# A change to a kernel

A Trainium2 kernel in Tile for eight cores. Each change is traced through the code before it is run; then its result is given, and at the end why.

## The inputs

From the reference program:

~~~python
kernel_name = 'mk_prb_d1_jaxref_r4_4adf6a'
~~~

The reference program's inputs, by name, type and shape, before any split over the cores:

~~~text
L0_attn_x: bfloat16 [1, 2048, 512]
L0_attn_x_q: bfloat16 [1, 1, 512]
L0_attn_x_k: bfloat16 [1, 1, 512]
L0_attn_x_v: bfloat16 [1, 1, 512]
L0_attn_Wq: bfloat16 [512, 512]
L0_attn_Wk: bfloat16 [512, 512]
L0_attn_Wv: bfloat16 [512, 512]
L0_attn_emb0: bfloat16 [1, 1, 512]
L0_attn_emb1: bfloat16 [1, 1, 512]
L0_ffn_Wr: bfloat16 [64, 512]
L0_ffn_router_bias: bfloat16 [64]
L0_ffn_affinity: bfloat16 [64, 4]
L0_ffn_te_W1: bfloat16 [256, 512]
L0_ffn_te_b1: bfloat16 [256]
L0_ffn_te_W2: bfloat16 [4, 256]
L0_ffn_te_b2: bfloat16 [4]
L0_ffn_Wg: bfloat16 [64, 512, 128]
L0_ffn_Wu: bfloat16 [64, 512, 128]
L0_ffn_Wd: bfloat16 [64, 128, 512]
L0_ffn_Sg: bfloat16 [2, 512, 512]
L0_ffn_Su: bfloat16 [2, 512, 512]
L0_ffn_Sd: bfloat16 [2, 512, 512]
~~~

## The kernel

This version passes the check below. Parts that the changes do not touch are left out, as marked.

~~~python
import numpy as np
import ml_dtypes
import concourse.bass as bass
from concourse import mybir
from concourse.kernels.custom_comms.mesh import (
    tile_mesh_allgather_device,
    tile_mesh_alltoall_device,
)
BF = mybir.dt.bfloat16
F32 = mybir.dt.float32
I32 = mybir.dt.int32
U32 = mybir.dt.uint32
ALU = mybir.AluOpType
ACTF = mybir.ActivationFunctionType
AX = mybir.AxisListType
ALL = [list(range(8))]
NT = 20
NTS = 16
CAP = 288
NX = NT - 8
T = 2048
TH = 0.001
def input_shard_spec():
    return {"L0_attn_x": (None, ("core_a", "core_b", "hbm"), None)}
def kernel(tc, ins, outs):
# ... lines 26 to 31 left out
    rows = lambda a: np.tile(np.asarray(a, dtype=np.float64)[None, :], (128, 1))
# ... lines 33 to 45 left out
    def build(parts, dt):
        off, o = {}, 0
        for n, a in parts:
            off[n] = (o, a.shape[1])
            o += a.shape[1]
        return off, np.concatenate([a for _, a in parts], 1).astype(dt)
# ... lines 52 to 57 left out
    xn_own_d = nc.dram_tensor("xn_own_d", [256, 512], BF)
    ret_d = nc.dram_tensor("ret_d", [8 * CAP, 512], BF)
    xn_all_d = ret_d[0:T, :]
    rcv_d = nc.dram_tensor("rcv_d", [8 * CAP + 128, 512], BF)
    from contextlib import ExitStack
    with ExitStack() as st:
        cst = st.enter_context(tc.tile_pool(name="cst", bufs=1))
        wk = st.enter_context(tc.tile_pool(name="wk", bufs=2))
        ps = st.enter_context(tc.tile_pool(name="ps", bufs=1, space=bass.MemoryType.PSUM))
        def ps1(tag, shape, dt=F32):
            return ps.tile(list(shape), dt, tag=tag, bufs=2 if tag in "Sgy" else 1, name="ps" + tag)
        def psS(shape=(128, 512), dt=F32):
            return ps1("S", shape, dt)
        turn = [0]
        def psR(shape=(128, 512), dt=F32):
            turn[0] += 1
            return ps1("Sg"[turn[0] % 2], shape, dt)
        ET = mybir.EngineType
        with tc.manual_schedule():
            def after(dma, ev):
                tc.add_manual_dep(getattr(dma, "ins", dma), getattr(ev, "ins", ev).name, mybir.DependencyInfo(mybir.DependencyClass.Sync, mybir.DependencyReason.DATA), reason="keep the DMA rings short")
            cbt = cst.tile(list(cb.shape), BF, name="cbt")
            cft = cst.tile(list(cf.shape), F32, name="cft")
            B = lambda n: cbt[:, offb[n][0]:offb[n][0] + offb[n][1]]
            C = lambda n: cft[:, offf[n][0]:offf[n][0] + offf[n][1]]
            xo = cst.tile([128, 2, 512], BF, name="xo")
            Wr_n = cst.tile([64, 512], BF, name="Wr_n")
            te1_n = cst.tile([128, 2, 512], BF, name="te1_n")
            te2_n = cst.tile([4, 256], BF, name="te2_n")
            aff = cst.tile([128, 64, 4], BF, name="aff")
            b1 = cst.tile([128, 2], BF, name="b1")
            b2 = cst.tile([128, 4], BF, name="b2")
            rb = cst.tile([128, 64], BF, name="rb")
            bef = cst.tile([1, 1024], BF, name="bef")
            ownm = cst.tile([128, 16], F32, name="ownm")
            mix = cst.tile([128, 3, 4], BF, name="mix")
            wn = {c: cst.tile([128, 4, 512], BF, name="wn" + c) for c in "qkv"}
            def load_wn(c):
                return nc.sync.dma_start(out=wn[c][:], in_=ins["L0_attn_W" + c][:, :].rearrange("(o p) d -> p o d", p=128))
# ... lines 97 to 108 left out
            kbt = cst.tile([65, T], BF, name="kbt")
            qb = cst.tile([65, T], BF, name="qb")
            va = cst.tile([128, 16, 65], BF, name="va")
            zero = cst.tile([128, 512], BF, name="zero")
# ... lines 113 to 117 left out
            warm = cst.tile([1, 2], F32, name="warm")
            nc.gpsimd.memset(warm[:], 0.0)
            nc.scalar.activation(warm[:, 0:1], warm[:, 0:1], ACTF.Gelu)
            bs = cst.tile([128, 2, 6], F32, name="bs")
            mv = cst.tile([128, 2, 2], F32, name="mv")
# ... lines 123 to 126 left out
            rs = cst.tile([128, 2], F32, name="rs")
            ve = cst.tile([128, 2], F32, name="ve")
            nc.vector.tensor_scalar(ve[:], mv[:, :, 1], 1e-5, None, op0=ALU.add)
            mh = cst.tile([128, 2], F32, name="mh")
            nc.gpsimd.memset(mh[:], -0.5)
            nc.gpsimd.tensor_tensor(rs[:], ve[:], mh[:], op=ALU.pow)
            xn = cst.tile([128, 2, 512], BF, name="xn")
            for i in range(2):
                nc.vector.tensor_scalar(xn[:, i, :], xo[:, i, :], mv[:, i, 0:1], rs[:, i:i + 1], op0=ALU.subtract, op1=ALU.mult)
            xT = cst.tile([128, 4, 256], BF, name="xT")
# ... lines 137 to 144 left out
            WrT = cst.tile([128, 4, 64], BF, name="WrT")
            nc.vector.tensor_copy(WrT[:], pw[:])
            te1T = cst.tile([128, 4, 256], BF, name="te1T")
# ... lines 148 to 155 left out
            te2T = cst.tile([128, 2, 4], F32, name="te2T")
# ... lines 157 to 161 left out
            for k in range(4):
                nc.tensor.matmul(pm[:, 4 + k:5 + k], xn[:, 1, k * 128:(k + 1) * 128], identb[:, 127:128], start=True, stop=True)
            xms = cst.tile([128, 8], F32, name="xms")
            ev_xms = nc.vector.tensor_copy(xms[:], pm[:])
            xma = cst.tile([128, 8, 8], F32, name="xma")
# ... lines 167 to 172 left out
            emb = cst.tile([128, 2, 512], BF, name="emb")
            embh = cst.tile([128, 2, 64], BF, name="embh")
# ... lines 175 to 179 left out
            WgS = cst.tile([128, 2, 8, 4, 128], BF, name="WgS")
            WdS = cst.tile([128, 8, 512], BF, name="WdS")
            Sgu = cst.tile([128, 2, 2, 4, 512], BF, name="Sgu", tag="big0")
            Sg, Su = Sgu[:, 0], Sgu[:, 1]
            Sd = cst.tile([128, 2, 4, 512], BF, name="Sd")
            def load_w(w, h):
                nmn = ("Wg", "Wu")[w]
                return nc.sync.dma_start(out=WgS[:, w, h * 4:h * 4 + 4].rearrange("p e k f -> p e (k f)"), in_=ins["L0_ffn_" + nmn][bass.ds(pid * 8 + h * 4, 4), :, :].rearrange("e (p k) f -> p e (k f)", k=4))
            def load_d(h):
                return nc.sync.dma_start(out=WdS[:, h * 4:h * 4 + 4], in_=ins["L0_ffn_Wd"][bass.ds(pid * 8 + h * 4, 4), :, :].rearrange("e f d -> f e d"))
            def load_s(tl, nmn, i):
                return nc.sync.dma_start(out=tl[:, i], in_=ins["L0_ffn_" + nmn][i].rearrange("(k p) d -> p k d", p=128))
            tile_mesh_allgather_device(tc, xn_all_d, xn_own_d[:, :], replica_groups=ALL)
            xnT = cst.tile([128, 4, 257], BF, name="xnT")
# ... lines 194 to 198 left out
            mixf = cst.tile([128, 3, 4], F32, name="mixf")
            nc.vector.tensor_copy(mixf[:], mix[:])
            D = cst.tile([128, 4, 256], BF, name="D")
            inT = cst.tile([128, 3, 4, 256], BF, name="inT")
            def mixin(ci):
                for k in range(4):
                    nc.scalar.activation(inT[:, ci, k, :], D[:, k, :], ACTF.Copy, scale=mixf[:, ci, k:k + 1])
            def mixadd(ci):
                nc.vector.tensor_add(inT[:, ci, :, :], inT[:, ci, :, :], xnT[:, :, 1:257])
            wT = {c: cst.tile([128, 4, 512], BF, name=f"wT{c}") for c in "qkv"}
            def wtrans(c):
                for h in range(2):
                    ptw = psR((128, 2, 512), BF)
                    for k in range(2):
                        for o in range(4):
                            nc.tensor.transpose(ptw[:, k, o * 128:(o + 1) * 128], wn[c][:, o, (2 * h + k) * 128:(2 * h + k + 1) * 128], identb)
                    nc.scalar.copy(wT[c][:, 2 * h:2 * h + 2, :], ptw[:])
            pr = ps1("o", [128, 3, 64])
            for k in range(4):
                nc.tensor.matmul(pr[:, 2, :], B("ones"), WrT[:, k, :], start=(k == 0), stop=(k == 3))
# ... lines 219 to 221 left out
            cs = cst.tile([128, 64], F32, name="cs")
            nc.vector.tensor_copy(cs[:], pr[:, 2, :])
            Lraw = cst.tile([128, 2, 64], F32, name="Lraw")
            nm = cst.tile([128, 2], F32, name="nm")
            nc.vector.tensor_scalar(nm[:], mv[:, :, 0], -1.0, None, op0=ALU.mult)
            for i in range(2):
                tmp = wk.tile([128, 64], F32, name="tmpl")
                nc.vector.scalar_tensor_tensor(tmp[:], cs[:], nm[:, i:i + 1], pr[:, i, :], op0=ALU.mult, op1=ALU.add)
                nc.vector.tensor_scalar(Lraw[:, i, :], tmp[:], rs[:, i:i + 1], None, op0=ALU.mult)
            LBr = cst.tile([128, 2, 64], F32, name="LBr")
            bc2 = lambda ap: ap.unsqueeze(1).to_broadcast([128, 2, 64])
            nc.vector.tensor_tensor(LBr[:], Lraw[:], bc2(rb[:]), op=ALU.add)
            wtrans("q")
            xmT = cst.tile([128, 4], F32, name="xmT")
            nc.vector.tensor_reduce(out=xmT[:], in_=xma[:, :, 0:4].rearrange("p r k -> p k r"), axis=AX.X, op=ALU.add)
            xmh = cst.tile([128, 2, 4], BF, name="xmh")
            nc.vector.tensor_copy(xmh[:, 0, :], xmT[:])
            nc.vector.tensor_sub(xmh[:, 1, :], xmT[:], xmh[:, 0, :])
            prv = cst.tile([128, 4, 8], F32, name="prv")
            nc.vector.tensor_tensor(prv[:], xma[:, :, 4:8].rearrange("p r k -> p k r"), ownm[:, 8:16].unsqueeze(1).to_broadcast([128, 4, 8]), op=ALU.mult)
            with nc.allow_low_precision("one nonzero term"):
                nc.vector.tensor_reduce(out=xnT[:, :, 0], in_=prv[:], axis=AX.X, op=ALU.add)
            nc.vector.tensor_sub(D[:], xnT[:, :, 0:256], xnT[:, :, 1:257])
            ph = ps1("t", [128, 2])
            for o in range(2):
                for k in range(4):
                    for w in range(2):
                        nc.tensor.matmul(ph[:, o:o + 1], te1T[:, k, o * 128:(o + 1) * 128], xmh[:, w, k:k + 1], start=(k == 0 and w == 0), stop=(k == 3 and w == 1))
            h1 = cst.tile([128, 2, 128], F32, name="h1")
            for o in range(2):
                nc.scalar.activation(h1[:, o, :], ph[:, o:o + 1].to_broadcast([128, 128]), ACTF.Gelu, bias=b1[:, o:o + 1], scale=1.0 / T)
            pz = ps1("t", [128, 4])
            for o in range(2):
                nc.tensor.matmul(pz[:], h1[:, o, :], te2T[:, o, :], start=(o == 0), stop=(o == 1))
            nc.scalar.activation(warm[:, 1:2], warm[:, 1:2], ACTF.Exp)
            z = cst.tile([128, 4], F32, name="z")
            ev_z = nc.vector.tensor_add(z[:], pz[:], b2[:])
            zm = cst.tile([128, 4], F32, name="zm")
            nc.vector.tensor_reduce(out=zm[:, 0:1], in_=z[:], axis=AX.X, op=ALU.max, negate=True)
            nc.scalar.activation(z[:], z[:], ACTF.Exp, bias=zm[:, 0:1], accum_out=zm[:, 1:2])
            mixin(0)
# ... lines 263 to 265 left out
            dom = cst.tile([128, 64], F32, name="dom")
# ... lines 267 to 269 left out
            qks = cst.tile([128, 8, 256], BF, name="qks")
            qks4 = qks[:].rearrange("p (m two) t -> p two m t", two=2)
            def qk(ci, c, hs=None):
                for h in (range(2) if hs is None else hs):
                    pq = psR((128, 2, 256))
                    for m in range(2):
                        for k in range(4):
                            nc.tensor.matmul(pq[:, m, :], wT[c][:, k, (2 * h + m) * 128:(2 * h + m + 1) * 128], inT[:, ci, k, :], start=(k == 0), stop=(k == 3))
                    for two in range(2):
                        nc.scalar.copy(qks4[ci * 64:(ci + 1) * 64, two, 2 * h:2 * h + 2], pq[two * 64:(two + 1) * 64])
            LB = cst.tile([128, 2, 64], F32, name="LB")
            nc.vector.tensor_tensor(LB[:], LBr[:], bc2(dom[:]), op=ALU.add)
            v8 = cst.tile([128, 2, 8], F32, name="v8")
            rep = cst.tile([128, 2, 64], F32, name="rep")
            for i in range(2):
                nc.vector.max(v8[:, i, :], LB[:, i, :])
            nc.vector.memset(v8[:, :, 4:8], 3.0e38)
            for i in range(2):
                nc.vector.match_replace(out=rep[:, i, :], in_to_replace=v8[:, i, :], in_values=LB[:, i, :], imm_value=-3.0e38)
            M = cst.tile([128, 2, 64], BF, name="M")
            nc.vector.tensor_tensor(M[:], LB[:], rep[:], op=ALU.is_gt)
            pk = ps1("y", [128, 3, 64])
            for i in range(2):
                nc.tensor.matmul(pk[:, 0, :], B("ones"), M[:, i, :], start=(i == 0), stop=(i == 1))
            cown = cst.tile([1, 64], BF, name="cown")
            nc.scalar.copy(cown[:], pk[0:1, 0, :])
            mixadd(0)
            embm = cst.tile([128, 512], F32, name="embm")
            base = cst.tile([128, 2, 512], F32, name="base")
            cnt = cst.tile([1, 8, 64], BF, name="cnt")
# ... lines 300 to 302 left out
            for i in range(2):
                nc.gpsimd.tensor_tensor(base[:, i, :], embm[:], xo[:, i, :], op=ALU.add)
            nc.tensor.matmul(pk[:, 1, :], B("ustr"), M[:, 0, :], start=True, stop=True)
            nc.tensor.matmul(pk[:, 2, :], B("ones"), M[:, 0, :], start=True, stop=False)
            nc.tensor.matmul(pk[:, 2, :], B("ustr"), M[:, 1, :], start=False, stop=True)
            wtrans("k")
            pb = ps1("t", [128, 2, 64])
            inc = cst.tile([128, 2, 64], BF, name="inc")
            Mf = M[:].rearrange("p i e -> p (i e)")
            incf = inc[:].rearrange("p i e -> p (i e)")
            nc.vector.tensor_tensor_scan(incf, B("rm64"), Mf, 0.0, op0=ALU.mult, op1=ALU.add)
            rk = cst.tile([128, 3, 64], F32, name="rk")
# ... lines 315 to 323 left out
            A = cst.tile([128, 8, 256], BF, name="A", tag="te1T")
            tile_mesh_alltoall_device(tc, A[:], qks[:], "R p S t -> S p R t", replica_groups=ALL)
            loc = cst.tile([128, 64], F32, name="loc")
            nc.vector.tensor_tensor_scan(loc[:], B("rm8"), rk[:, 0, :], 0.0, op0=ALU.mult, op1=ALU.add)
            nc.vector.tensor_sub(loc[:], loc[:], rk[:, 0, :])
            Qp = cst.tile([128, 2, 64], F32, name="Qp")
            nc.vector.tensor_tensor(Qp[:], rk[:, 1:3, :], bc2(loc[:]), op=ALU.add)
            nc.vector.tensor_scalar(Qp[:], Qp[:], 511.0, -256.0, op0=ALU.min, op1=ALU.add)
            def pick(dst, src):
                for i in range(2):
                    for j in range(4):
                        junk = wk.tile([128, 64], F32, name="junk", bufs=4)
                        nc.vector.scalar_tensor_tensor(junk[:], inc[:, i, :], float(j + 1), src[:, i, :], op0=ALU.is_equal, op1=ALU.mult, accum_out=dst[:, i * 4 + j:i * 4 + j + 1])
            w8 = lambda n, dt=F32: cst.tile([128, 8], dt, name=n)
            nti = cst.tile([128, 2, 64], I32, name="nti")
# ... lines 339 to 341 left out
            ntx = cst.tile([128, 64], F32, name="ntx")
            nc.vector.tensor_scalar(ntx[:], nti[:, 1, :], -1.0, 0.0, op0=ALU.add, op1=ALU.max)
            gr = cst.tile([128, 2, 64], F32, name="gr")
            nc.vector.tensor_tensor(gr[:], rk[:, 1:3, :], bc2(pb[:, 0, :]), op=ALU.add)
            Xi = cst.tile([128, 64], F32, name="Xi")
            nc.vector.tensor_tensor_scan(Xi[:], B("rm8"), ntx[:], 0.0, op0=ALU.mult, op1=ALU.add)
            dd = cst.tile([128, 64], F32, name="dd")
# ... lines 349 to 351 left out
            tt = cst.tile([128, 2, 64], F32, name="tt")
# ... lines 353 to 361 left out
            pji = cst.tile([128, 5, 8], I32, name="pji")
# ... lines 363 to 367 left out
            hl = cst.tile([128, 4, 8], F32, name="hl")
# ... lines 369 to 375 left out
            hb = cst.tile([128, 4, 8], BF, name="hb")
# ... lines 377 to 379 left out
            shg = cst.tile([128, 8, 256], BF, name="shg", tag="wTk")
            shu = cst.tile([128, 8, 2, 256], BF, name="shu")
            def shared_in(m):
                pg = psR((128, 2, 256))
                for w, tl in ((0, Sg), (1, Su)):
                    for k in range(4):
                        nc.tensor.matmul(pg[:, w, :], tl[:, m // 4, k, (m % 4) * 128:(m % 4 + 1) * 128], xnT[:, k, 1:257], start=(k == 0), stop=(k == 3))
                nc.scalar.activation(shg[:, m, :], pg[:, 0, :], ACTF.Tanh, scale=0.5)
                nc.scalar.copy(shu[:, m], pg[:])
            after(load_w(1, 0), ev_hl)
            oh0 = cst.tile([128, 8, 128], BF, name="oh0", tag="xn")
            oh = cst.tile([128, 2, 8, 128], BF, name="oh")
            hoh = cst.tile([128, 8, 8 * NT], BF, name="hoh", tag="bef")
            ptb = ps1("o", [128, 2, 8 * NT])
            b8 = lambda ap, n: ap.unsqueeze(2).to_broadcast([128, 8, n])
            nc.vector.tensor_tensor(oh0[:], B("iota128").unsqueeze(1).to_broadcast([128, 8, 128]), b8(hb[:, 1, :], 128), op=ALU.is_equal)
            for c in range(8):
# ... lines 397 to 400 left out
            Xo = cst.tile([128, 8, 8], F32, name="Xo")
            nc.vector.tensor_tensor(Xo[:], Xi[:].rearrange("p (c e) -> p e c", c=8), ownm[:, 0:8].unsqueeze(1).to_broadcast([128, 8, 8]), op=ALU.mult)
            Xow = w8("Xow")
            nc.vector.tensor_reduce(out=Xow[:], in_=Xo[:], axis=AX.X, op=ALU.add)
            tec = cst.tile([128, NX, 8], F32, name="tec")
            nc.vector.tensor_tensor(tec[:], C("iotx").unsqueeze(2).to_broadcast([128, NX, 8]), Xow[:].unsqueeze(1).to_broadcast([128, NX, 8]), op=ALU.is_ge)
            shared_in(0)
            for w in range(2):
                for c in range(8):
                    nc.tensor.matmul(ptb[:, w, :], oh[:, w, c, :], hoh[:, c, :], start=(c == 0), stop=(c == 7))
            wtrans("v")
            tb = cst.tile([128, 8, 2, NT], BF, name="tb")
            ev_tb = nc.vector.tensor_copy(tb[:].rearrange("p s w n -> p w s n"), ptb[:].rearrange("p w (s n) -> p w s n", s=8))
            rt = cst.tile([128, 8, 2, NT], BF, name="rt")
            tile_mesh_alltoall_device(tc, rt[:].rearrange("p r v n -> p r (v n)"), tb[:].rearrange("p s v n -> p s (v n)"), "R p S f -> S p R f", replica_groups=ALL)
            Af = A[:].rearrange("p r t -> p (r t)")
            hold = cst.tile([128, T], BF, name="hold", tag="wnq")
            up = cst.tile([128, T], BF, name="up", tag="wnk")
# ... lines 419 to 421 left out
            wn_ = lambda n, dt=F32: cst.tile([128, NT], dt, name=n)
            nz = cst.tile([128, 8, NT], F32, name="nz")
            ev_nz = nc.vector.scalar_tensor_tensor(nz[:], rt[:, :, 0, :], 0.0, C("src256").unsqueeze(2).to_broadcast([128, 8, NT]), op0=ALU.not_equal, op1=ALU.mult)
            so, s1, s2, ab = wn_("so"), wn_("s1"), wn_("s2"), wn_("ab")
            nc.vector.tensor_reduce(out=so[:], in_=nz[:].rearrange("p r n -> p n r"), axis=AX.X, op=ALU.add)
            nc.vector.tensor_reduce(out=s1[:], in_=rt[:, :, 0, :].rearrange("p r n -> p n r"), axis=AX.X, op=ALU.add)
            nc.vector.scalar_tensor_tensor(ab[:], s1[:], -1.0, s1[:], op0=ALU.mult, op1=ALU.max)
            nc.vector.tensor_scalar(ab[:], ab[:], -1.0, 0.0, op0=ALU.add, op1=ALU.max)
            gidx, sidx = wn_("gidx", I32), wn_("sidx", I32)
            ev_g = nc.vector.tensor_tensor(gidx[:], ab[:], so[:], op=ALU.add)
            after(load_d(0), ev_tb)
# ... lines 433 to 435 left out
            vs = cst.tile([128, 2, 512], BF, name="vs", tag="xT")
# ... lines 437 to 441 left out
            for m in range(1, 4):
                shared_in(m)
            xgs = []
            for s in range(NTS):
                xg = cst.tile([128, 512], BF, name=f"xg{s}")
                ev = nc.gpsimd.indirect_dma_start(out=xg[:], out_offset=None, in_=ret_d[:, :], in_offset=bass.IndirectOffsetOnAxis(ap=gidx[:, s:s + 1], axis=0))
                xgs.append(xg)
                if s == 7:
# ... lines 450 to 452 left out
                if s in (11, 13):
                    after(load_s(Sd, "Sd", s == 13), ev)
            bits = cst.tile([128, T], BF, name="bits", tag="oh")
            for s in range(NTS, NT):
                xgs.append(cst.tile([128, 512], BF, name=f"xg{s}"))
            nc.vector.tensor_tensor_scan(bits[:], up[:], hold[:], -0.5, op0=ALU.max, op1=ALU.min)
            tef = cst.tile([128, NX], F32, name="tef")
            nc.vector.tensor_reduce(out=tef[:], in_=tec[:], axis=AX.X, op=ALU.add)
            xti = cst.tile([1, 1], I32, name="xti")
            nc.vector.tensor_scalar(xti[:], Xow[0:1, 7:8], float(NTS - 8), None, op0=ALU.is_gt)
            tei = cst.tile([128, NX], I32, name="tei")
            nc.vector.tensor_scalar(tei[:], tef[:], 7.0, None, op0=ALU.min)
            nc.vector.tensor_reduce(out=s2[:], in_=rt[:, :, 1, :].rearrange("p r n -> p n r"), axis=AX.X, op=ALU.add)
            nc.vector.scalar_tensor_tensor(s2[:], so[:], CAP / 256.0, s2[:], op0=ALU.mult, op1=ALU.add)
            neg_ = wn_("neg_")
# ... lines 468 to 473 left out
            def fT(s0, eng):
                pair = (s0, s0 + 1)
                ptx = ps1("t", [128, 2, 4, 128], BF)
                for b, s in enumerate(pair):
                    xgk = xgs[s][:].rearrange("s (p k) -> s k p", k=4)
                    for k in range(4):
                        nc.tensor.transpose(ptx[:, b, k, :], xgk[:, k, :], identb)
                xgT = [wk.tile([128, 4, 128], BF, name=f"xgT{b}", bufs=2) for b in range(2)]
                eng(xgT[0][:], ptx[:, 0])
                eng(xgT[1][:], ptx[:, 1])
                fst[s0] = xgT
            def fG(s0):
                pair = (s0, s0 + 1)
                xgT = fst[s0]
                pg = ps1("g", [128, 2, 2, 128])
                wdv = {}
                for b, s in enumerate(pair):
                    if s < 8:
                        wgv = lambda w, k: WgS[:, w, s, k, :]
                        wdv[s] = WdS[:, s, :]
                    else:
                        ev = xev[s - 8]
                        wgv = lambda w, k: WgS[:, w, bass.ds(ev, 1), k, :].rearrange("p a f -> p (a f)")
                        wdv[s] = WdS[:, bass.ds(ev, 1), :].rearrange("p a d -> p (a d)")
                    for w in range(2):
                        for k in range(4):
                            nc.tensor.matmul(pg[:, w, b, :], wgv(w, k), xgT[b][:, k, :], start=(k == 0), stop=(k == 3))
                th = wk.tile([128, 2, 128], F32, name="the", bufs=3)
                nc.scalar.activation(th[:], pg[:, 0], ACTF.Tanh, scale=0.5)
                fst[s0] = (pg, th, wdv)
            def fH(s0):
                pg, th, wdv = fst[s0]
                nc.vector.scalar_tensor_tensor(th[:], th[:], 1.0, pg[:, 0], op0=ALU.add, op1=ALU.mult)
                hT = wk.tile([128, 2, 128], BF, name="hT", bufs=3)
                nc.vector.tensor_tensor(hT[:], th[:], pg[:, 1], op=ALU.mult)
                fst[s0] = (hT, wdv)
            def fY(s0, eng):
                pair = (s0, s0 + 1)
                hT, wdv = fst[s0]
                py = [ps1("y", [128, 512]) for b in range(2)]
                ye = [wk.tile([128, 512], BF, name=f"ye{b}", bufs=3) for b in range(2)]
                for b, s in enumerate(pair):
                    nc.tensor.matmul(py[b][:], hT[:, b, :], wdv[s], start=True, stop=True)
                for b, s in enumerate(pair):
                    (nc.scalar.copy if b else eng)(ye[b][:], py[b][:])
                fst[s0] = ye
            def fS(s0):
                ye = fst[s0]
                for b, s in enumerate((s0, s0 + 1)):
                    ins_ = nc.gpsimd.indirect_dma_start(out=ret_d[:, :], out_offset=bass.IndirectOffsetOnAxis(ap=sidx[:, s:s + 1], axis=0), in_=ye[b][:], in_offset=None, bounds_check=8 * CAP - 1, oob_is_err=False)
                    ins_ = getattr(ins_, "ins", ins_)
                    if s:
                        tc.declare_no_dep(ins_, group="ret", reason="the slots of different tiles return to different rows")
                    tc.add_to_no_dep_group("ret", ins_)
            qt = qb[:].rearrange("p (g b i q) -> p g b i q", g=2, b=4, i=2)
            atts = [cst.tile([128, 8, 64], BF, name=f"att{i}") for i in range(2)]
            def score(i, g, jt):
                b0 = max(0, -((8 * g + i - jt) // 2))
                w = 512 - b0 * 128
                diag = 8 * g + 2 * b0 + i == jt
                pS = psR() if i else psS()
                nc.tensor.matmul(pS[:, 0:w], kbt[:, jt * 128:(jt + 1) * 128], qt[:, g, b0:4, i, :], start=True, stop=not diag)
                if diag:
                    nc.tensor.matmul(pS[:, 0:128], identb, B("neg"), start=False, stop=True)
                Pt = wk.tile([128, 512], BF, name="Pt", bufs=5)
                nc.scalar.activation(Pt[:, 0:w], pS[:, 0:w], ACTF.Exp, scale=4.0)
                return Pt, b0 * 128, w
            def value(i, g, jt, po, sc):
                Pt, lo, w = sc
                nc.tensor.matmul(po[:, lo:512], va[:, jt, :], Pt[:, 0:w], start=(jt == 0), stop=(jt == 8 * g + 6 + i))
            def norm_a(po):
                oT = wk.tile([65, 512], BF, name="oT")
                nc.vector.tensor_copy(oT[:], po[:])
                return oT
            def norm_b(i, g, oT):
                pot = psS((128, 4, 66), BF)
                for b in range(4):
                    nc.tensor.transpose(pot[:, b, 0:65], oT[:, b * 128:(b + 1) * 128], identb[0:65, 0:65])
                rd = wk.tile([128, 4], F32, name="rd")
                nc.vector.reciprocal(rd[:], pot[:, :, 64])
                nc.vector.tensor_scalar(rd[:], rd[:], 0.5, None, op0=ALU.mult)
                for b in range(4):
                    nc.vector.scalar_tensor_tensor(atts[i][:, g * 4 + b, :], pot[:, b, 0:64], rd[:, b:b + 1], dE[:], op0=ALU.mult, op1=ALU.mult)
            def attention(i):
                pend, tail = [], []
                for _ in range(1):
                    for g in range(2):
                        po = ps1("o", [65, 512])
                        for jt in range(8 * g + 7 + i):
                            pend.append((i, g, jt, po, score(i, g, jt)))
                            if len(pend) > 3:
                                v = pend.pop(0)
                                value(*v)
                                if tail and v[2] >= 1:
                                    norm_b(*tail.pop())
                                if v[2] == 8 * v[1] + 6 + v[0]:
                                    tail.append((v[0], v[1], norm_a(v[3])))
                            yield
                while pend:
                    v = pend.pop(0)
                    value(*v)
                if tail:
                    norm_b(*tail.pop())
                norm_b(i, 1, norm_a(po))
                yield
            units = [attention(i) for i in range(2)]
            def att_(n, i=0):
                for _ in range(n):
                    next(units[i], None)
            V_ = nc.vector.tensor_copy
            A_ = nc.scalar.copy
            xv = nc.values_load(xti[0:1, 0:1], engines=[ET.Pool], min_val=0, max_val=1)
            with tc.If(xv > 0):
                for s in range(NTS, NT):
                    nc.gpsimd.indirect_dma_start(out=xgs[s][:], out_offset=None, in_=ret_d[:, :], in_offset=bass.IndirectOffsetOnAxis(ap=gidx[:, s:s + 1], axis=0))
            hsT = cst.tile([128, 8, 256], BF, name="hsT", tag="wTq")
            def shared_h(m):
                nc.vector.scalar_tensor_tensor(hsT[:, m:m + 2, :], shg[:, m:m + 2, :], 1.0, shu[:, m:m + 2, 0, :], op0=ALU.add, op1=ALU.mult)
                nc.vector.tensor_tensor(hsT[:, m:m + 2, :], hsT[:, m:m + 2, :], shu[:, m:m + 2, 1, :], op=ALU.mult)
            fT(0, A_)
            nc.vector.tensor_copy(qb[0:64, :], bits[0:64, :])
            fG(0)
            fT(2, A_)
            fH(0)
            nc.vector.tensor_copy(kbt[0:64, :], bits[64:128, :])
            dE = cst.tile([128, 64], F32, name="dE")
            nc.vector.tensor_tensor(dE[:], embh[:, 1, :], embh[:, 0, :], op=ALU.subtract)
            am = cst.tile([128, 6], F32, name="am")
            def bits_max(q):
                nc.vector.tensor_reduce(out=am[:, 2 + q:3 + q], in_=bits[:, q * 512:(q + 1) * 512], axis=AX.X, op=ALU.max, apply_absolute_value=True)
            hm = cst.tile([128, 2, 8], I32, name="hm")
            ovf = w8("ovf")
            def ovf_bits():
                nc.vector.tensor_scalar(hm[:, 0, :], pji[:, 1, :], 63, None, op0=ALU.bitwise_and)
                nc.vector.tensor_scalar(hm[:, 1, :], pji[:, 1, :], 6, None, op0=ALU.arith_shift_right)
                nc.vector.tensor_scalar(ovf[:], hm[:, 0, :], float(NT), None, op0=ALU.is_ge)
                nc.vector.tensor_tensor(ovf[:], ovf[:], ovq[:], op=ALU.max)
                nc.vector.tensor_scalar(ovf[:], ovf[:], 1.0, None, op0=ALU.min)
            L = cst.tile([128, 2, 64], F32, name="L")
            nmx = cst.tile([128, 2, 4], F32, name="nmx")
            E = cst.tile([128, 2, 64], F32, name="E")
            sE = cst.tile([128, 2, 64], F32, name="sE")
            wj = w8("wj")
            def weights_a():
                nc.vector.tensor_tensor(L[:], Lraw[:], bc2(dom[:]), op=ALU.add)
                nc.vector.tensor_reduce(out=nmx[:, :, 0], in_=L[:], axis=AX.X, op=ALU.max, negate=True)
                for i in range(2):
                    nc.scalar.activation(E[:, i, :], L[:, i, :], ACTF.Exp, bias=nmx[:, i, 0:1], accum_out=nmx[:, i, 1:2])
                    nc.vector.scalar_tensor_tensor(sE[:, i, :], E[:, i, :], 1.0, M[:, i, :], op0=ALU.mult, op1=ALU.mult, accum_out=nmx[:, i, 2:3])
            bad = cst.tile([128, 3], BF, name="bad")
            def bad_a():
                nc.vector.tensor_reduce(out=am[:, 0:1], in_=ovf[:], axis=AX.X, op=ALU.max)
                nc.vector.tensor_reduce(out=am[:, 1:2], in_=am[:, 2:6], axis=AX.X, op=ALU.max)
                nc.vector.tensor_scalar(am[:, 1:2], am[:, 1:2], 0.5, 1.0, op0=ALU.is_le, op1=ALU.subtract)
                nc.vector.tensor_copy(bad[:, 0:1], am[:, 0:1])
                nc.vector.tensor_scalar(bad[:, 1:2], am[:, 1:2], -1.0, None, op0=ALU.mult)
                nc.vector.tensor_scalar(bad[:, 2:3], Xow[:, 7:8], float(NTS - 8), None, op0=ALU.is_gt)
            badi = cst.tile([1, 4], I32, name="badi")
            def bad_b():
                pbad = ps1("t", [1, 3])
                nc.tensor.matmul(pbad[:], B("ones")[:, 0:1], bad[:], start=True, stop=True)
                nc.vector.tensor_scalar(badi[:, 0:3], pbad[:], 0.0, None, op0=ALU.is_gt)
                with nc.allow_low_precision("flags"):
                    nc.vector.tensor_reduce(out=badi[:, 3:4], in_=pbad[:, 0:2], axis=AX.X, op=ALU.max)
            nov, rrow = w8("nov"), w8("rrow")
            rri = w8("rri", I32)
            dg = cst.tile([128, 8, 128], BF, name="dg", tag="xn")
            def weights_c():
                nc.vector.scalar_tensor_tensor(nmx[:, :, 3], nmx[:, :, 1], 1e-8, nmx[:, :, 2], op0=ALU.mult, op1=ALU.add)
                nc.vector.reciprocal(nmx[:, :, 3], nmx[:, :, 3])
                nc.vector.tensor_scalar(nmx[:, :, 3], nmx[:, :, 3], 0.5, None, op0=ALU.mult)
                nc.vector.scalar_tensor_tensor(rrow[:], hm[:, 1, :], float(CAP), hl[:, 2, :], op0=ALU.mult, op1=ALU.add)
                nc.vector.tensor_scalar(rrow[:], rrow[:], 256.0, None, op0=ALU.add)
                nc.vector.tensor_scalar(nov[:], ovf[:], -1.0, 1.0, op0=ALU.mult, op1=ALU.add)
                for i in range(2):
                    nc.vector.scalar_tensor_tensor(wj[:, i * 4:i * 4 + 4], wj[:, i * 4:i * 4 + 4], nmx[:, i, 3:4], nov[:, i * 4:i * 4 + 4], op0=ALU.mult, op1=ALU.mult)
                nc.vector.scalar_tensor_tensor(rrow[:], ovf[:], 16384.0, rrow[:], op0=ALU.mult, op1=ALU.add)
                nc.vector.tensor_scalar(rri[:], rrow[:], 8.0 * CAP, None, op0=ALU.min)
            def diag_w():
                for c in range(8):
                    nc.vector.tensor_scalar(dg[:, c, :], identb, wj[:, c:c + 1], None, op0=ALU.mult)
            def weights_b(i):
                for j in range(4):
                    junk = wk.tile([128, 64], F32, name="junk", bufs=4)
                    nc.vector.scalar_tensor_tensor(junk[:], inc[:, i, :], float(j + 1), sE[:, i, :], op0=ALU.is_equal, op1=ALU.mult, accum_out=wj[:, i * 4 + j:i * 4 + j + 1])
            ex = {
                0: lambda: ovf_bits(),
                1: lambda: (bits_max(0), shared_h(0)),
                2: lambda: (bits_max(1), shared_h(2)),
                3: lambda: (bits_max(2), weights_a()),
                4: lambda: (bits_max(3), weights_b(0)),
                5: lambda: (weights_b(1), bad_a()),
                6: lambda: (bad_b(), shared_h(4)),
                7: lambda: weights_c(),
            }
            _, xev = nc.values_load_multi_w_load_instructions(tei[0:1, 0:NTS - 8], engines=[ET.PE], min_val=0, max_val=7, skip_runtime_bounds_check_because="tei counts the experts already passed, at least 0, and is clamped to 7")
            for k in range(8):
                s0 = 2 * k
                if k < 6:
                    fT(s0 + 4, V_)
                att_(1)
                if k < 7:
                    ex[k]()
                if k < 7:
                    fG(s0 + 2)
                if k in (1, 3, 5, 7):
                    shared_in(4 + k // 2)
                else:
                    att_(1)
                fY(s0, V_)
                fS(s0)
                if k < 7:
                    fH(s0 + 2)
                att_(1)
            FIVE = [ET.PE, ET.Activation, ET.DVE, ET.SP, ET.Pool]
            weights_c()
            bt = nc.values_load(badi[0:1, 2:3], engines=FIVE, min_val=0, max_val=1)
            with tc.If(bt > 0):
                _, xe2 = nc.values_load_multi_w_load_instructions(tei[0:1, NTS - 8:NX], engines=[ET.PE], min_val=0, max_val=7, skip_runtime_bounds_check_because="tei counts the experts already passed, at least 0, and is clamped to 7")
                xev = list(xev) + list(xe2)
                for s in range(NTS, NT, 2):
                    fT(s, V_)
                    fG(s)
                    fH(s)
                    fY(s, V_)
                    fS(s)
            att_(100)
            pys = {}
            def shared_mm(i):
                py = pys[i] = ps1("t", [128, 512])
                for m in range(8):
                    nc.tensor.matmul(py[:], hsT[:, m, i * 128:(i + 1) * 128], Sd[:, m // 4, m % 4, :], start=(m == 0), stop=(m == 7))
            def shared_add(i):
                nc.vector.scalar_tensor_tensor(base[:, i, :], pys[i][:], 0.5, base[:, i, :], op0=ALU.mult, op1=ALU.add)
            shared_h(6)
            bv = nc.values_load(badi[0:1, 3:4], engines=FIVE, min_val=0, max_val=128)
            with tc.If(bv > 0):
                bq = nc.values_load(badi[0:1, 1:2], engines=FIVE, min_val=0, max_val=1)
                with tc.If(bq > 0):
                    wm = cst.tile([128, 2, 4096], BF, name="wm", tag="big0")
                    mx = cst.tile([128, 4], F32, name="mx")
                    ml = cst.tile([128, 65], BF, name="ml")
# ... lines 716 to 721 left out
                    pS = psS()
                    nc.tensor.matmul(pS[:, 0:128], B("neg"), identb, start=True, stop=True)
                    nc.vector.tensor_copy(wm[:, 0, 1920:2048], pS[:, 0:128])
                    with tc.For_i(0, 16) as ft_:
                        for c in range(4):
                            pS = psS()
                            nc.tensor.matmul(pS[:], qb[0:64, bass.ds(ft_ * 128, 128)], kbt[0:64, c * 512:c * 512 + 512], start=True, stop=False)
                            nc.tensor.matmul(pS[:], identb, wm[:, 0, bass.ds((15 - ft_) * 128 + c * 512, 512)], start=False, stop=True)
                            nc.vector.tensor_reduce(out=mx[:, c:c + 1], in_=pS[:], axis=AX.X, op=ALU.max)
                        nc.vector.tensor_reduce(out=ml[:, 64:65], in_=mx[:], axis=AX.X, op=ALU.max, negate=True)
                        pS = psS()
                        nc.tensor.matmul(pS[0:65, 0:128], ml[:], identb, start=True, stop=True)
                        nc.vector.tensor_copy(qb[64:65, bass.ds(ft_ * 128, 128)], pS[64:65, 0:128])
                    pof = [ps1(n, [65, 512]) for n in "ot"]
                    for g in range(2):
                        nc.tensor.matmul(pof[g][:], va[:, 0, :], zero[:], start=True, stop=False)
                    with tc.For_i(0, 15) as fj:
                        for g in range(2):
                            pS = psS()
                            nc.tensor.matmul(pS[:], kbt[:, bass.ds(fj * 128, 128)], qt[:, g, :, 0, :], start=True, stop=False)
                            nc.tensor.matmul(pS[:], identb, wm[:, 1, bass.ds((8 * g + 15 - fj) * 128, 1024)].rearrange("p (b two q) -> p b two q", two=2, q=128)[:, :, 0, :], start=False, stop=True)
                            Pt = wk.tile([128, 512], BF, name="Pt", bufs=5)
                            nc.scalar.activation(Pt[:], pS[:], ACTF.Exp, scale=4.0)
                            nc.tensor.matmul(pof[g][:], va[:, bass.ds(fj, 1), :].rearrange("p a f -> p (a f)"), Pt[:], start=False, stop=False)
                    for g in range(2):
                        nc.tensor.matmul(pof[g][:], va[:, 0, :], zero[:], start=False, stop=True)
                        norm_b(0, g, norm_a(pof[g]))
                bo = nc.values_load(badi[0:1, 0:1], engines=FIVE, min_val=0, max_val=1)
                with tc.If(bo > 0):
                    fbt = cst.tile([128, 1792], BF, name="fbt", tag="wnq")
# ... lines 752 to 754 left out
                    fL = cst.tile([128, 2, 64], F32, name="fL")
                    fE = cst.tile([128, 2, 64], F32, name="fE")
                    fn = cst.tile([128, 2, 4], F32, name="fn")
                    fo = cst.tile([128, 2, 64], F32, name="fo")
                    nc.vector.tensor_tensor(fL[:], Lraw[:], bc2(dom[:]), op=ALU.add)
                    nc.vector.tensor_reduce(out=fn[:, :, 0], in_=fL[:], axis=AX.X, op=ALU.max, negate=True)
                    for i in range(2):
                        nc.scalar.activation(fE[:, i, :], fL[:, i, :], ACTF.Exp, bias=fn[:, i, 0:1], accum_out=fn[:, i, 1:2])
# ... lines 763 to 772 left out
                    ft = cst.tile([128, 256], F32, name="ft")
                    with tc.For_i(0, 64) as fe:
# ... lines 775 to 782 left out
                        nc.vector.scalar_tensor_tensor(ft[:], ft[:], 1.0, pS[:, 0, :], op0=ALU.add, op1=ALU.mult)
                        nc.vector.scalar_tensor_tensor(fh, ft[:], 0.5, pS[:, 1, :], op0=ALU.mult, op1=ALU.mult)
                        for i in range(2):
                            pS = psS()
                            nc.tensor.matmul(pS[:], fh[:, i * 128:(i + 1) * 128], fd, start=True, stop=True)
                            nc.vector.scalar_tensor_tensor(base[:, i, :], pS[:], fE[:, i, bass.ds(fe, 1)], base[:, i, :], op0=ALU.mult, op1=ALU.add)
            shared_h(6)
            diag_w()
            atr = [cst.tile([128, 8, 64], BF, name=f"atr{i}") for i in range(2)]
            rgs = []
            rcv = rcv_d[0:8 * CAP, :]
            def fetch(cs):
                for c in cs:
                    rg = cst.tile([128, 512], BF, name=f"rg{c}", tag=f"xg{c}")
                    nc.gpsimd.indirect_dma_start(out=rg[:], out_offset=None, in_=rcv_d[:, :], in_offset=bass.IndirectOffsetOnAxis(ap=rri[:, c:c + 1], axis=0))
                    rgs.append(rg)
            with tc.collective(replica_groups=ALL, shared_outs=[rcv, atr[0][:]], sems=2) as cc:
                inc0 = cc.remote_dma_broadcast_einops(rcv, ret_d[:, :], remote_sem=cc.sems[0], rearrange="R (S q) d -> S (R q) d", sizes={"q": CAP})
                inc1 = cc.remote_dma_broadcast_einops(atr[0][:], atts[0][:], remote_sem=cc.sems[1], rearrange="R P S F -> S P R F")
                cc.wait_inc(cc.sems[0], inc0, acquire=[rcv])
                fetch(range(6))
                cc.wait_inc(cc.sems[1], inc1, acquire=[atr[0][:]])
            ga = cst.tile([128, 2, 2, 8, 256], BF, name="ga", tag="big0")
            gv = [[ga[:, i, h] for h in range(2)] for i in range(2)]
            outv = out[0].rearrange("(r i p) d -> p i r d", p=128, i=2)
            def combine(i):
                pf = ps1("y", [128, 512])
                for j in range(4):
                    c = i * 4 + j
                    nc.tensor.matmul(pf[:], dg[:, c, :], rgs[c][:], start=(j == 0), stop=(j == 3))
                nc.vector.tensor_add(base[:, i, :], base[:, i, :], pf[:])
            def fin_(i):
                fin = cst.tile([128, 512], BF, name=f"fin{i}")
                nc.vector.tensor_add(fin[:], base[:, i, :], atr[i][:].rearrange("p r f -> p (r f)"))
                return fin
            def send(cc, i, fin):
                for h in range(2):
                    cc.remote_dma_broadcast_einops(gv[i][h], fin[:, h * 256:(h + 1) * 256], remote_sem=cc.sems[h], repeat="R p d -> S p R d")
            def store(cc, i):
                for h in range(2):
                    cc.wait_inc(cc.sems[h], 16, acquire=[gv[i][h]])
                    nc.sync.dma_start(out=outv[:, i, :, h * 256:(h + 1) * 256], in_=gv[i][h])
            att_(8, 1)
            shared_mm(0)
            shared_add(0)
            att_(5, 1)
            shared_mm(1)
            shared_add(1)
            att_(4, 1)
            combine(0)
            fin0 = fin_(0)
            att_(100, 1)
            with tc.collective(replica_groups=ALL, shared_outs=gv[0] + [atr[1][:]], sems=3) as cc:
                send(cc, 0, fin0)
                fetch(range(6, 8))
                inc1 = cc.remote_dma_broadcast_einops(atr[1][:], atts[1][:], remote_sem=cc.sems[2], rearrange="R P S F -> S P R F")
                store(cc, 0)
                cc.wait_inc(cc.sems[2], inc1, acquire=[atr[1][:]])
            combine(1)
            fin1 = fin_(1)
            with tc.collective(replica_groups=ALL, shared_outs=gv[1], sems=2) as cc:
                send(cc, 1, fin1)
                store(cc, 1)
~~~

## The check

Each version is built for the chip and then run in the instruction-level simulator with its race detector on. The run must end, and the outputs must be finite and agree with the reference within bounds. A version can fail by a data race, a semaphore race, a deadlock, NaN or inf, wrong values, a read of memory that it has not written, or a refusal by the build. The simulator fills memory that was never written with NaN and refuses most reads of bytes that still belong to an earlier tile. Tile gives a tile its slot at its first write; tiles of one tag take their slots in the order in which the code first writes them, while other ready work may be reordered; a deadlock over slots is found when the kernel is built.

## Change 1, to the kernel above

~~~diff
--- before.py
+++ after.py
@@ -574,7 +574,9 @@
                     value(*v)
                 if tail:
                     norm_b(*tail.pop())
-                norm_b(i, 1, norm_a(po))
+                last = norm_a(po)
+                yield
+                norm_b(i, 1, last)
                 yield
             units = [attention(i) for i in range(2)]
             def att_(n, i=0):
@@ -598,9 +600,14 @@
             nc.vector.tensor_copy(kbt[0:64, :], bits[64:128, :])
             dE = cst.tile([128, 64], F32, name="dE")
             nc.vector.tensor_tensor(dE[:], embh[:, 1, :], embh[:, 0, :], op=ALU.subtract)
-            am = cst.tile([128, 6], F32, name="am")
-            def bits_max(q):
-                nc.vector.tensor_reduce(out=am[:, 2 + q:3 + q], in_=bits[:, q * 512:(q + 1) * 512], axis=AX.X, op=ALU.max, apply_absolute_value=True)
+            am = cst.tile([128, 2], F32, name="am")
+            amb = cst.tile([128, 512], I32, name="amb", tag="te1T")
+            def bits_max():
+                bi = bits[:].bitcast(I32)
+                nc.vector.tensor_tensor(amb[:], bi[:, 0:512], bi[:, 512:1024], op=ALU.bitwise_or)
+                for w in (256, 128):
+                    nc.vector.tensor_tensor(amb[:, 0:w], amb[:, 0:w], amb[:, w:2 * w], op=ALU.bitwise_or)
+                nc.vector.tensor_reduce(out=am[:, 1:2], in_=amb[:, 0:128].bitcast(BF), axis=AX.X, op=ALU.max, apply_absolute_value=True)
             hm = cst.tile([128, 2, 8], I32, name="hm")
             ovf = w8("ovf")
             def ovf_bits():
@@ -623,7 +630,6 @@
             bad = cst.tile([128, 3], BF, name="bad")
             def bad_a():
                 nc.vector.tensor_reduce(out=am[:, 0:1], in_=ovf[:], axis=AX.X, op=ALU.max)
-                nc.vector.tensor_reduce(out=am[:, 1:2], in_=am[:, 2:6], axis=AX.X, op=ALU.max)
                 nc.vector.tensor_scalar(am[:, 1:2], am[:, 1:2], 0.5, 1.0, op0=ALU.is_le, op1=ALU.subtract)
                 nc.vector.tensor_copy(bad[:, 0:1], am[:, 0:1])
                 nc.vector.tensor_scalar(bad[:, 1:2], am[:, 1:2], -1.0, None, op0=ALU.mult)
@@ -658,13 +664,13 @@
                     nc.vector.scalar_tensor_tensor(junk[:], inc[:, i, :], float(j + 1), sE[:, i, :], op0=ALU.is_equal, op1=ALU.mult, accum_out=wj[:, i * 4 + j:i * 4 + j + 1])
             ex = {
                 0: lambda: ovf_bits(),
-                1: lambda: (bits_max(0), shared_h(0)),
-                2: lambda: (bits_max(1), shared_h(2)),
-                3: lambda: (bits_max(2), weights_a()),
-                4: lambda: (bits_max(3), weights_b(0)),
-                5: lambda: (weights_b(1), bad_a()),
-                6: lambda: (bad_b(), shared_h(4)),
-                7: lambda: weights_c(),
+                1: lambda: shared_h(0),
+                2: lambda: shared_h(2),
+                3: lambda: weights_a(),
+                4: lambda: (weights_b(0), shared_h(4)),
+                5: lambda: (weights_b(1), bits_max()),
+                6: lambda: (shared_h(6), bad_a()),
+                7: lambda: bad_b(),
             }
             _, xev = nc.values_load_multi_w_load_instructions(tei[0:1, 0:NTS - 8], engines=[ET.PE], min_val=0, max_val=7, skip_runtime_bounds_check_because="tei counts the experts already passed, at least 0, and is clamped to 7")
             for k in range(8):
@@ -672,12 +678,11 @@
                 if k < 6:
                     fT(s0 + 4, V_)
                 att_(1)
-                if k < 7:
-                    ex[k]()
+                ex[k]()
                 if k < 7:
                     fG(s0 + 2)
-                if k in (1, 3, 5, 7):
-                    shared_in(4 + k // 2)
+                if k in (1, 2, 3, 4):
+                    shared_in(3 + k)
                 else:
                     att_(1)
                 fY(s0, V_)
@@ -686,7 +691,20 @@
                     fH(s0 + 2)
                 att_(1)
             FIVE = [ET.PE, ET.Activation, ET.DVE, ET.SP, ET.Pool]
-            weights_c()
+            pys = {}
+            def shared_mm(i, tag):
+                py = pys[i] = ps1(tag, [128, 512])
+                for m in range(8):
+                    nc.tensor.matmul(py[:], hsT[:, m, i * 128:(i + 1) * 128], Sd[:, m // 4, m % 4, :], start=(m == 0), stop=(m == 7))
+            def shared_add(i):
+                nc.vector.scalar_tensor_tensor(base[:, i, :], pys[i][:], 0.5, base[:, i, :], op0=ALU.mult, op1=ALU.add)
+            att_(2)
+            shared_mm(0, "t")
+            shared_add(0)
+            att_(1)
+            shared_mm(1, "g")
+            att_(100)
+            shared_add(1)
             bt = nc.values_load(badi[0:1, 2:3], engines=FIVE, min_val=0, max_val=1)
             with tc.If(bt > 0):
                 _, xe2 = nc.values_load_multi_w_load_instructions(tei[0:1, NTS - 8:NX], engines=[ET.PE], min_val=0, max_val=7, skip_runtime_bounds_check_because="tei counts the experts already passed, at least 0, and is clamped to 7")
@@ -697,15 +715,6 @@
                     fH(s)
                     fY(s, V_)
                     fS(s)
-            att_(100)
-            pys = {}
-            def shared_mm(i):
-                py = pys[i] = ps1("t", [128, 512])
-                for m in range(8):
-                    nc.tensor.matmul(py[:], hsT[:, m, i * 128:(i + 1) * 128], Sd[:, m // 4, m % 4, :], start=(m == 0), stop=(m == 7))
-            def shared_add(i):
-                nc.vector.scalar_tensor_tensor(base[:, i, :], pys[i][:], 0.5, base[:, i, :], op0=ALU.mult, op1=ALU.add)
-            shared_h(6)
             bv = nc.values_load(badi[0:1, 3:4], engines=FIVE, min_val=0, max_val=128)
             with tc.If(bv > 0):
                 bq = nc.values_load(badi[0:1, 1:2], engines=FIVE, min_val=0, max_val=1)
@@ -786,7 +795,7 @@
                             pS = psS()
                             nc.tensor.matmul(pS[:], fh[:, i * 128:(i + 1) * 128], fd, start=True, stop=True)
                             nc.vector.scalar_tensor_tensor(base[:, i, :], pS[:], fE[:, i, bass.ds(fe, 1)], base[:, i, :], op0=ALU.mult, op1=ALU.add)
-            shared_h(6)
+            weights_c()
             diag_w()
             atr = [cst.tile([128, 8, 64], BF, name=f"atr{i}") for i in range(2)]
             rgs = []
@@ -805,12 +814,12 @@
             ga = cst.tile([128, 2, 2, 8, 256], BF, name="ga", tag="big0")
             gv = [[ga[:, i, h] for h in range(2)] for i in range(2)]
             outv = out[0].rearrange("(r i p) d -> p i r d", p=128, i=2)
-            def combine(i):
+            def combine(i, dst):
                 pf = ps1("y", [128, 512])
                 for j in range(4):
                     c = i * 4 + j
                     nc.tensor.matmul(pf[:], dg[:, c, :], rgs[c][:], start=(j == 0), stop=(j == 3))
-                nc.vector.tensor_add(base[:, i, :], base[:, i, :], pf[:])
+                nc.vector.tensor_add(dst, base[:, i, :], pf[:])
             def fin_(i):
                 fin = cst.tile([128, 512], BF, name=f"fin{i}")
                 nc.vector.tensor_add(fin[:], base[:, i, :], atr[i][:].rearrange("p r f -> p (r f)"))
@@ -822,15 +831,11 @@
                 for h in range(2):
                     cc.wait_inc(cc.sems[h], 16, acquire=[gv[i][h]])
                     nc.sync.dma_start(out=outv[:, i, :, h * 256:(h + 1) * 256], in_=gv[i][h])
-            att_(8, 1)
-            shared_mm(0)
-            shared_add(0)
-            att_(5, 1)
-            shared_mm(1)
-            shared_add(1)
-            att_(4, 1)
-            combine(0)
-            fin0 = fin_(0)
+            att_(12, 1)
+            nc.vector.tensor_add(base[:, 0, :], base[:, 0, :], atr[0][:].rearrange("p r f -> p (r f)"))
+            att_(3, 1)
+            fin0 = cst.tile([128, 512], BF, name="fin0")
+            combine(0, fin0[:])
             att_(100, 1)
             with tc.collective(replica_groups=ALL, shared_outs=gv[0] + [atr[1][:]], sems=3) as cc:
                 send(cc, 0, fin0)
@@ -838,7 +843,7 @@
                 inc1 = cc.remote_dma_broadcast_einops(atr[1][:], atts[1][:], remote_sem=cc.sems[2], rearrange="R P S F -> S P R F")
                 store(cc, 0)
                 cc.wait_inc(cc.sems[2], inc1, acquire=[atr[1][:]])
-            combine(1)
+            combine(1, base[:, 1, :])
             fin1 = fin_(1)
             with tc.collective(replica_groups=ALL, shared_outs=gv[1], sems=2) as cc:
                 send(cc, 1, fin1)
~~~

### Trace

1. Hunks in order.
 - `attention`: the last `norm_a`/`norm_b` pair gets a `yield` between (tile `oT`, PSUM tags "o" and "S").
 - `am` shrinks to [128,2]. New `amb` [128,512] I32 takes tag "te1T". `bits_max` becomes an OR tree plus one reduce.
 - `bad_a` loses the reduce over `am[:, 2:6]`.
 - The `ex` table is reordered. `ex[k]()` also runs at k=7. `shared_in` moves to k=1..4.
 - `weights_c()` moves from before the `bt` block to after the `bv` block.
 - `shared_mm`/`shared_add` move ahead of the `bt` block, on tags "t" and "g". `att_(100)` moves with them. Both late `shared_h(6)` calls go.
 - `combine` gets a destination. `fin0` is written by `combine`, and `atr[0]` is added to `base` first.

2. Generator of unit 0. The jt loops yield 7 + 15 = 22 times. In the k loop `att_(1)` runs 8 + 8 times plus the else branch at k = 0, 5, 6, 7, giving 20 (formerly 0, 2, 4, 6, also 20). `att_(2)` reaches 22. `att_(1)` resumes after the last yield, drains `pend`, runs `norm_a`, and yields. `att_(100)` runs `norm_b(i, 1, last)`. Are `atts[0]` complete before the fallback and the broadcast? `att_(100)` stands above both `tc.If` blocks. `oT` has two slots and only one is held across the yield.

3. Tag "o" has one slot. The g=1 `po` is first written by a `value` call. Pops are in order, so `norm_a` of g=0 is issued in the trip that pops its last value, ahead of that write. The new yield holds only `oT`, not `po`, so no cycle forms.

4. `shared_in` and `shared_h`. m = 0..3 run earlier. k=1..4 gives 3+k = 4, 5, 6, 7. `shared_h(0)` at k=1 reads 0,1; `shared_h(2)` at k=2 reads 2,3. `shared_h(4)` at k=4 comes before that trip's `shared_in(7)`, but reads slices 4 and 5, written in trips 1 and 2. `shared_h(6)` at k=6 reads 6 and 7, written at k=3 and k=4. All of `hsT` is thus written before `shared_mm`. The two removed calls only recomputed the same product.

5. PSUM. S, g and y have two slots each, o and t one each: eight banks. Can `shared_in` on "g" starve `fG`? At k=1, `fG(4)` holds one slot until `fH(4)`. `pg` of `fG(2)` was consumed by `fH(2)` at the end of k=0. `shared_in(4)` may use the second slot and is drained by its own Tanh and copy. At k=4 the same holds with `fG(10)`. Neither needs a later instruction to free it.

6. Tag "t": `fT` last takes it at k=5. `bad_b` takes it at k=7, read by its two vector instructions. `shared_mm(0, "t")` follows and `shared_add(0)` frees it before the `bt` block's `fT`. `shared_mm(1, "g")` stays held through `att_(100)`, which for unit 0 uses only `psS`. `shared_add(1)` frees it before the `bt` block's `fG`.

7. `amb` in "te1T": te1T is 2048 bytes, A is 8*256*2 = 4096, amb is 512*4 = 2048, so the slot does not grow. A is still needed by the instructions that read `Af`; those lines are partly left out, but they stand before the scan into `bits`. `amb` is first written at k=5, so its write waits for A's release. Does any printed line read A later? `Af` is not named again after the first half in the printed lines. A's remote writes land before its local readers.

8. OR tree by numbers. `bits` is 2048 bf16, 1024 I32. First OR: 0:512 with 512:1024 into `amb`. Then w=256: 0:256 with 256:512. Then w=128: 0:128 with 128:256. The reduce reads 128 I32 as 256 bf16. Every one of 2048 elements is folded in, low half with low half. The Trainium skill says OR is exact on the 32-bit lane in raw-bit mode. In-place output equals in0 exactly, and in1 is disjoint. All operands start at partition 0.

9. Is an OR a valid stand-in for a maximum? Exponent and mantissa bits only grow under OR, so, unless the OR forms a NaN pattern, the magnitude is at least the largest member and a value over 0.5 is not missed. ±0.5 are 0x3F00 and 0xBF00; their OR is 0xBF00, magnitude 0.5, still `is_le`. Smaller values could raise the flag falsely (0x3E80 | 0x3F00 = 1.0), which sends the kernel into the exact branch, not to a wrong result.

10. Flags. `ovf` is written at k=0, `am[:, 1:2]` at k=5, `bad_a` at k=6 writes all three columns of `bad`, and `bad_b` at k=7 writes `badi` 0..3. The loads of `badi[0:1, 2:3]` and `3:4` come afterwards. No reader of `am[:, 2:6]` is left.

11. `weights_c` later. Its inputs are `nmx` and `sE` (k=3), `wj` (k=4, 5), `hm`, `hl` and `ovf`. It runs once, so `wj` is scaled once. `diag_w` and `fetch` (via `rri`) follow it. Could the fallback read `rri`, `nov` or scaled `wj`? Printed lines there use their own `fL`, `fE`, `fn`, `fo`; lines 763 to 772 are left out.

12. `base`. `shared_add` now precedes the fallback's accumulation, but both only add into `base`, in an order that Tile keeps. `Sd` loads follow gathers that do not depend on `shared_mm`, so an earlier read merely waits.

13. Ending. Unit 1 yields 8 + 16 times in its loops; 12 + 3 calls, then `att_(100, 1)` finishes it before `atts[1]` is sent. `atr[0]` is acquired by `cc.wait_inc(cc.sems[1], ...)` before the new add reads it. `combine(0, fin0[:])` reads `rgs` 0..3, within `fetch(range(6))`, with one PSUM input `pf`, and writes SBUF bf16. `fin0` = base + atr + pf is the same sum in another order. `combine(1, base[:, 1, :])` keeps the old form after `fetch(range(6, 8))`. The collectives and their semaphore counts are unchanged.

14. Weighing: no fault emerges from the printed lines. The riskiest new access is `amb` over A's slot, closed by its first write at k=5, after the scan into `bits` that consumes the data from A. Residual risk is in the unprinted fallback lines and in builder acceptance of the bitcast operands. The forecast is a pass.

Verdict before the run: it passes the check (chance of passing: 80 in 100).

### Result

The version passed the check.

## Why change 1 passed

A near version deadlocked:

~~~text
concourse.bass_interp.DeadlockException: Deadlock detected!
Tile pst_1549 (needed by I-1539, BassTileConditionalBlock from kernel.py::708) is waiting for a slot of tag 't' of pool 'ps' (bufs=1); all of that tag's slots are held by pst_1490.
If the tiles on a line above must be live at the same time, raise bufs= for their tag or give some of them another tag.
Core 0, ins I-1648, InstTensorLoad from kernel.py::717 deadlocked waiting for instruction I-1539, BassTileConditionalBlock from kernel.py::708 to start in instruction I-1648
[cut]
~~~

From that version to this one:

~~~diff
--- before.py
+++ after.py
@@ -692,5 +692,4 @@
                 att_(1)
             FIVE = [ET.PE, ET.Activation, ET.DVE, ET.SP, ET.Pool]
-            weights_c()
             pys = {}
             def shared_mm(i, tag):
@@ -702,7 +701,9 @@
             att_(2)
             shared_mm(0, "t")
+            shared_add(0)
             att_(1)
             shared_mm(1, "g")
             att_(100)
+            shared_add(1)
             bt = nc.values_load(badi[0:1, 2:3], engines=FIVE, min_val=0, max_val=1)
             with tc.If(bt > 0):
@@ -795,6 +796,5 @@
                             nc.tensor.matmul(pS[:], fh[:, i * 128:(i + 1) * 128], fd, start=True, stop=True)
                             nc.vector.scalar_tensor_tensor(base[:, i, :], pS[:], fE[:, i, bass.ds(fe, 1)], base[:, i, :], op0=ALU.mult, op1=ALU.add)
-            for i in range(2):
-                shared_add(i)
+            weights_c()
             diag_w()
             atr = [cst.tile([128, 8, 64], BF, name=f"atr{i}") for i in range(2)]
~~~

Tag "t" of pool `ps` has one slot, because `ps1` gives `bufs=2` only to tags "S", "g" and "y". Moving `shared_mm(0, "t")` ahead of `with tc.If(bt > 0):` puts a held "t" tile in front of a block whose `fT` also needs "t". What keeps it right is `shared_add(0)` directly after `shared_mm(0, "t")`: it is the last read of that tile, so the slot is free before the block starts.

The near version lacked that line and had `for i in range(2): shared_add(i)` after the `bv` block. Its message says `pst_1549`, needed by the conditional block I-1539, waits for tag 't' held by `pst_1490`: the tile of `shared_mm(0, "t")`, the only earlier "t" tile whose last reader stood behind that block. I-1648, at line 717 the load of `bv` by the diff's line numbers, waits for that block, which is line 708. The adds stood behind the `bv` block and update `base`, which the fallback in it also updates, so they could not free the slot first.

The rule, from the message and the code: where `tc.manual_schedule()` keeps the written order, as here, a tile in a one-slot tag that is first written before a conditional block that needs the tag for another tile must have its last reader before that block too. `shared_add(1)` likewise frees one of the two "g" slots; the message names only 't', and a version without that line alone is not run. The earlier passing kernel called `shared_mm` after both blocks, each followed at once by its `shared_add`.

On a chip. No chip run of this version is shown, and a pass in the simulator leaves that open.

The trace in hindsight. The forecast was right. Step 6 decided it: "`shared_add(0)` frees it before the `bt` block's `fT`" is the line whose absence deadlocked the near version, although step 14 named `amb` as the riskiest access instead.

Step 4 says "The two removed calls only recomputed the same product". In the old kernel the first late `shared_h(6)` was the first to compute slices 6 and 7; only the second repeated it. Step 11 says "Its inputs are `nmx` and `sE` (k=3)". `weights_c` never reads `sE`; `weights_b` does.

Step 7 rested on left-out lines around `Af`, and step 11 on left-out fallback lines. The pass settles the build's acceptance of the bitcast operands, doubted in step 14. Whether the fallback arms ran is not shown.

To carry over. When a matmul into a PSUM tag with one slot is moved ahead of a conditional block whose body uses the same tag, check that the tile's last reader was moved ahead of the block too.
